# A change to a kernel

A Trainium2 kernel in raw Bass. Each change is traced through the code before it is run; then its result is given, and at the end why.

## The inputs

The reference program's inputs, by name, type and shape:

~~~text
L0_attn_x: float32 [4, 512, 128]
L0_attn_Wq: float32 [128, 128]
L0_attn_Wk: float32 [128, 128]
L0_attn_Wv: float32 [128, 128]
L0_attn_Wp: float32 [128, 128]
L0_attn_bp: float32 [128]
L0_attn_conv_w: float32 [128, 3]
L0_attn_conv_b: float32 [128]
L0_ffn_Wqkv: float32 [6, 128, 3072]
L0_ffn_q_scale: float32 [6, 64]
L0_ffn_k_scale: float32 [6, 64]
L0_ffn_Wo: float32 [6, 1024, 128]
L0_ffn_ln_g: float32 [6, 128]
L0_ffn_ln_b: float32 [6, 128]
L0_ffn_W1: float32 [6, 128, 682]
L0_ffn_b1: float32 [6, 682]
L0_ffn_W2: float32 [6, 341, 128]
L0_ffn_b2: float32 [6, 128]
L1_attn_Wq: float32 [128, 128]
L1_attn_Wk: float32 [128, 128]
L1_attn_Wv: float32 [128, 128]
L1_attn_Wo: float32 [128, 128]
L1_attn_alibi_slopes: float32 [16]
L1_attn_power: float32 [1]
L1_ffn_w_gate: int32 [384, 128]
L1_ffn_w_up: int32 [384, 128]
L1_ffn_w_down: int32 [128, 384]
~~~

## The kernel

This version passes the check below. Parts that the changes do not touch are left out, as marked.

~~~python
from contextlib import ExitStack
import numpy as np
import concourse.bass as bass
from concourse import mybir
F32 = mybir.dt.float32
BF16 = mybir.dt.bfloat16
I32 = mybir.dt.int32
ALU = mybir.AluOpType
ACT = mybir.ActivationFunctionType
AX = mybir.AxisListType
P = 128
B, N, DIM = 4, 512, 128
TILES = B * N // P
DEPTH, W = 6, 32
# ... lines 15 to 21 left out
def add_and_normalise(nc, tag, sems, before, ident, X, yT, XT, x_dram=None, out_dram=None):
    first, last = yT is None, out_dram is not None
    with ExitStack() as ctx:
# ... lines 25 to 32 left out
        rounds = [r for r in (0, 1) if not (first and r == 0) and not (last and r == 1)]
        per = len(rounds)
        def wait(eng, name, value):
            eng.wait_ge(sems[name], before[name] + value)
        with nc.Block() as block:
            @block.sync
            def _(sp):
# ... lines 40 to 43 left out
                if last:
# ... lines 45 to 49 left out
            def _(pe):
# ... lines 51 to 55 left out
                if not last:
# ... lines 57 to 62 left out
            def _(act):
# ... lines 64 to 72 left out
                if not last:
                    for b in range(B):
                        wait(act, "x_turned", b + 1)
                        act.activation(XT[:, b, 1:1 + N], ps_x[:, b, :], ACT.Copy).then_inc(sems["xt_out"], 1)
            @block.vector
            def _(dve):
                dve.memset(eps[:, :], LN_EPS).then_inc(sems["eps_set"], 1)
                if not last:
# ... lines 81 to 83 left out
                for b in range(B):
                    for r in rounds:
# ... lines 86 to 98 left out
                        mean = mv[:, r, 4 * b:4 * b + 4, 0:1].broadcast_to([P, 4, DIM])
# ... lines 100 to 105 left out
                        dve.tensor_tensor(t[:, b, :, :], t[:, b, :, :],
                                          rs[:, r, 4 * b:4 * b + 4].unsqueeze(2).broadcast_to([P, 4, DIM]),
                                          ALU.mult).then_inc(sems["scaled"], 1)
                        if not r:
                            wait(dve, "scaled", n)
                            dve.tensor_tensor(X[:, b, :, :], X[:, b, :, :], t[:, b, :, :], ALU.add).then_inc(sems["added"], 1)
        for name, count in (("loaded", 16 * B * first), ("y_turned", B * (not first)), ("stat", 4 * B * per), ("aggr", 4 * B * per),
                            ("lned", B * per), ("rstd", B * per), ("centred", B * per), ("scaled", B * per),
                            ("added", B * (not first)), ("x_turned", B * (not last)), ("stored", 16 * B * last),
                            ("eps_set", 1), ("xt_out", B * (not last))):
            before[name] += count
# ... lines 117 to 120 left out
def linear_attention(nc, w, XT, YT):
    with ExitStack() as ctx:
        sb = lambda name, shape, dt=F32: ctx.enter_context(nc.sbuf_tensor("la_" + name, shape, dt))
        ps = lambda name, shape, dt=F32: ctx.enter_context(nc.psum_tensor("la_" + name, shape, dt))
        sem = lambda name: ctx.enter_context(nc.semaphore("la_" + name))
# ... lines 126 to 140 left out
        with nc.Block() as block:
# ... lines 142 to 168 left out
            def _(act):
                act.wait_ge(loaded, 80)
                def work(b):
                    act.wait_ge(kv_proj, b + 1)
                    act.activation(v1[:, :, 0:DIM], ps_kv[:, :, DIM:], ACT.Copy).then_inc(v_out, 1)
# ... lines 174 to 184 left out
            def _(dve):
                dve.memset(v1[:, :, DIM:], 1.0).then_inc(ones_set, 1)
                dve.wait_ge(loaded, 80)
                def work(b):
# ... lines 189 to 198 left out
                    dve.tensor_scalar(conv[:, :], x[:, 0:N], vec[:, 0:1], vec[:, 3:4], ALU.mult, ALU.add).then_inc(convd, 1)
                    for k in (1, 2):
                        dve.wait_ge(convd, b * 3 + k)
                        dve.scalar_tensor_tensor(out=conv[:, :], in0=x[:, k:k + N], scalar=vec[:, k:k + 1], in1=conv[:, :],
                                                 op0=ALU.mult, op1=ALU.add).then_inc(convd, 1)
                    dve.wait_ge(exped, b + 1)
                    dve.scalar_tensor_tensor(out=phi_k[:, :, :], in0=ps_kv[:, :, 0:DIM], scalar=0.0,
                                             in1=neg[:, 1, :].rearrange("p (t c) -> p t c", t=4),
                                             op0=ALU.max, op1=ALU.add).then_inc(phi, 1)
                    dve.scalar_tensor_tensor(out=phi_q[:, :], in0=ps_q[:, :], scalar=0.0, in1=neg[:, 0, :],
                                             op0=ALU.max, op1=ALU.add).then_inc(phi, 1)
# ... lines 210 to 219 left out
                    dve.tensor_tensor(mix[:, :], mix[:, :], conv[:, :], ALU.add).then_inc(mixed, 1)
                over_elements(dve, work)
def windowed_attention_stack(nc, w, XT):
    with ExitStack() as ctx:
        sb = lambda name, shape, dt=F32: ctx.enter_context(nc.sbuf_tensor(name, shape, dt))
        ps = lambda name, shape, dt=F32: ctx.enter_context(nc.psum_tensor(name, shape, dt))
        sem = lambda name: ctx.enter_context(nc.semaphore(name))
# ... lines 227 to 229 left out
        w_down = sb("w_down", [P, 3, DIM])
        qk_gain = sb("qk_gain", [P, 4])
        ffn_vec = sb("ffn_vec", [P, 9])
        cos_t = sb("cos_t", [P, 2, N])
        sin_t = sb("sin_t", [P, 2, N])
        head_ones = sb("head_ones", [P, P])
        mean_ones = sb("mean_ones", [P, P])
        ident16 = sb("ident16", [P, P], BF16)
        mask16 = sb("mask16", [P, N], BF16)
        xs = sb("xs", [P, N])
        tab_c = sb("tab_c", [P, 2, 2, N])
        tab_s = sb("tab_s", [P, 2, 2, N])
        sq = sb("sq", [P, 2, 2, N])
        sqs = sb("sqs", [P, 2, N])
        raw = sb("raw", [P, 2, 2, N])
        rn = sb("rn", [P, 2, N])
        qkn = sb("qkn", [P, 2, 2, N])
        qkc = sb("qkc", [P, 2, 2, N])
        qkr = sb("qkr", [P, 2, 2, N])
        pair = sb("pair", [P, 2, 2, 2, W + N])
        prob = sb("prob", [P, 16, 2, W])
        probT = sb("probT", [P, 16, 2, W])
        band = sb("band", [P, 2, 16, 5 * W])
        smax = sb("smax", [P, 16])
        ssum = sb("ssum", [P, 16])
        srec = sb("srec", [P, 16])
        v_sb = sb("v_sb", [P, 4, 4, 256])
        o_sb = sb("o_sb", [P, 8, N])
        x1 = sb("x1", [P, 1 + N])
        xs2 = sb("xs2", [P, N])
        cen = sb("cen", [P, N])
        cen2 = sb("cen2", [P, N])
        rstd = sb("rstd", [P, N])
        xn = cen2
        hid = sb("hid", [P, 3, N])
        eps_b = sb("eps_b", [P, 2])
        ps_qk = ps("ps_qk", [P, 2, N])
        ps_s = ps("ps_s", [P, 2, N])
        ps_n = ps("ps_n", [P, 2, N])
        ps_w = ps("ps_w", [P, 2, N])
        head_w = [sem(f"head_w{s}") for s in range(4)]
        gain_w = sem("gain_w")
        wo_w, up_w, down_w, vec_w = sem("wo_w"), sem("up_w"), sem("down_w"), sem("vec_w")
        const_w = sem("const_w")
        zeroed = sem("zeroed")
        xs_ready = sem("xs_ready")
        qk_proj = sem("qk_proj")
        squared = sem("squared")
        raw_out = sem("raw_out")
        sq_added = sem("sq_added")
        norm_summed = sem("norm_summed")
        norm_ln = sem("norm_ln")
        rnorm = sem("rnorm")
        tables = sem("tables")
        normed = sem("normed")
        turned = sem("turned")
        rotated = sem("rotated")
        paired = [sem("paired0"), sem("paired1")]
        scored = sem("scored")
        maxed = sem("maxed")
        shifted = sem("shifted")
        exped = sem("exped")
        summed = sem("summed")
        recipd = sem("recipd")
# ... lines 294 to 299 stand in the diff
        o_out = sem("o_out")
        wo_done = sem("wo_done")
        x1_done = sem("x1_done")
        xs2_done = sem("xs2_done")
        mean_done = sem("mean_done")
        cen_done = sem("cen_done")
        cen2_done = sem("cen2_done")
        var_done = sem("var_done")
        var_ln = sem("var_ln")
        rstd_done = sem("rstd_done")
        xn_half = sem("xn_half")
        xn_done = sem("xn_done")
        up_done = sem("up_done")
        gelu_done = sem("gelu_done")
        hid_done = sem("hid_done")
        down_done = sem("down_done")
        x_done = sem("x_done")
        def live(i, s, lag):
            return not isinstance(i, int) or 0 <= 4 * i + s - lag < GROUPS
        def tail_live(i):
            return not isinstance(i, int) or 0 <= i - 2 < STEPS
        def upto(i, s, lag, per=1, part=None):
            part = per if part is None else part
            if isinstance(i, int):
                n = 4 * i + s - lag
                if n < 0:
                    return None
                if n >= GROUPS:
                    return per * GROUPS
                return per * n + part
            return i * (4 * per) + (per * (s - lag) + part)
        def step(i, lag, per=1, part=None):
            part = per if part is None else part
            if isinstance(i, int):
                k = i - lag
                if k < 0:
                    return None
                return per * min(k, STEPS - 1) + part if k < STEPS else per * STEPS
            return i * per + (part - per * lag)
        def wait(eng, s, value):
            if value is not None:
                eng.wait_ge(s, value)
        def layer_of(i, lag=0):
            return (i - lag) // 4 + 1 if isinstance(i, int) else ((i - lag) >> 2) + 1
        def run(eng, slots):
            for i in (0, 1):
                slots(i)
            with eng.Fori(2, STEPS) as i:
                slots(i)
            for i in (STEPS, STEPS + 1):
                slots(i)
        with nc.Block() as block:
            @block.sync
            def _(sp):
                def after(s, value):
                    if value is not None:
                        sp.wait_ge(s, value)
                        sp.wait_ge(zeroed, 4)
                def load_group(layer, s):
                    sp.dma_start(w_qkv[:, s, :], w["w_qkv"][layer, s]).then_inc(head_w[s], 16)
                def load_rest(layer, used=None):
                    after(wo_done, used)
                    sp.dma_start(w_o[:, :, :], w["w_o"][layer]).then_inc(wo_w, 16)
                    after(up_done, None if used is None else used * 6)
# ... lines 364 to 369 left out
                def pair_up(n, s):
                    par = s % 2
                    after(rotated, n + 1)
                    for h in range(4):
                        for half in range(2):
                            to = 64 * (h % 2) + 32 * half
                            sp.dma_start(pair[to:to + 32, par, :, h // 2, W:],
                                         qkr[32 * h:32 * h + 32, :, half, :]).then_inc(paired[par], 16)
                sp.wait_ge(zeroed, 4)
# ... lines 379 to 389 left out
                def layer_steps(layer):
                    for b in range(4):
                        i = layer * 4 + b
                        for s in range(4):
                            if not isinstance(layer, int) or i + s > 0:
                                pair_up(i * 4 + (s - 1), s - 1)
                            if b == 3 and (not isinstance(layer, int) or layer < DEPTH - 1):
                                after(v_proj, i * 8 + (2 * s + 2))
                                load_group(layer + 1, s)
                                if s == 3:
                                    after(tables, i + 1)
                                    load_gain(layer + 1)
                        if b == 1 and (not isinstance(layer, int) or layer > 0):
                            load_rest(layer, layer * 4)
                layer_steps(0)
                with sp.Fori(1, DEPTH - 1) as layer:
                    layer_steps(layer)
                layer_steps(DEPTH - 1)
                pair_up(GROUPS - 1, 3)
                sp.wait_ge(x_done, B + STEPS)
            @block.tensor
            def _(pe):
                pe.wait_ge(const_w, 96)
                def project_qk(i, s, x):
                    if x:
                        wait(pe, raw_out, upto(i, s, 0, 2, 1))
                    else:
                        if s == 0:
                            wait(pe, xs_ready, step(i, 0))
                        pe.wait_ge(head_w[s], layer_of(i) * 16)
                        wait(pe, raw_out, upto(i, s, 1, 2))
                    for half in range(2):
                        c = (2 * x + half) * P
                        mm = pe.matmul(ps_qk[:, half, :], w_qkv[:, s, c:c + P], xs[:, :], start=True, stop=True)
                    mm.then_inc(qk_proj, 1)
                def project_v(i, s):
                    wait(pe, v_out, upto(i, s, 1, 2))
                    last = (x1_done, cen_done, var_ln, hid_done)[s]
                    wait(pe, last, step(i, 2, 3) if s == 3 else step(i, 2))
                    for k in range(2):
                        for t in (2 * k, 2 * k + 1):
                            mm = pe.matmul(ps_w[:, k, (t % 2) * 256:(t % 2) * 256 + 256],
                                           xs[:, t * P:t * P + P], w_qkv[:, s, 512:768],
                                           start=(t % 2 == 0), stop=True, skip_group_check=True)
                        mm.then_inc(v_proj, 1)
                def sum_norms(i, s):
                    for x in range(2):
                        wait(pe, sq_added, upto(i, s, 0, 2, x + 1))
                        wait(pe, o_out, upto(i, s, 4, 2, x + 1))
                        pe.matmul(ps_n[:, x, :], head_ones[:, :], sqs[:, x, :],
                                  start=True, stop=True).then_inc(norm_summed, 1)
                def score(i, s):
                    par = s % 2
                    wait(pe, shifted, upto(i, s, 3))
                    if isinstance(i, int):
                        pe.wait_ge(paired[par], 128 * ((4 * i + s - 2) // 2 + 1))
                    else:
                        pe.wait_ge(paired[par], i * 256 + 128 * ((s - 2) // 2 + 1))
                    for e in range(2):
                        pe.matmul(ps_s[:, e, :], ident16[:, :], mask16[:, :], start=True, stop=False,
                                  skip_group_check=True)
                    for t in range(4):
                        for p in range(2):
                            for wd in range(4):
                                for e in range(2):
                                    r = slice(64 * e, 64 * e + 64)
                                    tok = P * t + W * wd
                                    c = (2 * t + p) * 2 * W
                                    mm = pe.matmul(ps_s[W * wd:W * wd + W, e, c:c + 2 * W],
                                                   pair[r, par, 0, p, W + tok:2 * W + tok],
                                                   pair[r, par, 1, p, tok:tok + 2 * W],
                                                   start=False, stop=True, skip_group_check=True)
                    mm.then_inc(scored, 1)
# ... lines 463 to 468 stand in the diff
                        for t in range(4):
                            width = min(5 * W, N - P * t)
                            for e in range(2):
                                mm = pe.matmul(ps_n[64 * e:64 * e + 64, p, P * t:P * t + width],
                                               v_sb[:, s, t, (2 * p + e) * 64:(2 * p + e) * 64 + 64],
                                               band[:, par, e * 8 + 2 * t + p, 0:width],
                                               start=(t == 0), stop=(t == 3), skip_group_check=True)
                        mm.then_inc(pv_done, 1)
                def attn_out(i):
                    wait(pe, o_out, upto(i, 0, 5, 2))
                    pe.wait_ge(wo_w, layer_of(i, 2) * 16)
                    wait(pe, v_out, upto(i, 0, 1, 2))
                    before = step(i, 3)
                    wait(pe, x_done, None if before is None else before + B)
                    for c in range(8):
                        mm = pe.matmul(ps_w[:, 0, :], w_o[:, c, :], o_sb[:, c, :], start=(c == 0), stop=(c == 7))
                    mm.then_inc(wo_done, 1)
                def mean(i):
                    wait(pe, xs2_done, step(i, 2))
                    wait(pe, v_out, upto(i, 1, 1, 2))
                    pe.matmul(ps_w[:, 0, :], mean_ones[:, :], xs2[:, :], start=True, stop=True).then_inc(mean_done, 1)
                def variance(i):
                    wait(pe, cen2_done, step(i, 2))
                    wait(pe, v_out, upto(i, 1, 0, 2))
                    pe.matmul(ps_w[:, 0, :], mean_ones[:, :], cen2[:, :], start=True, stop=True).then_inc(var_done, 1)
                def up(i):
                    wait(pe, xn_done, step(i, 2))
                    pe.wait_ge(up_w, layer_of(i, 2) * 16)
                    wait(pe, v_out, upto(i, 2, 0, 2))
                    for k, (gate, c) in enumerate(((1, 0), (1, 1), (0, 0), (0, 1), (1, 2), (0, 2))):
                        m = min(P, INNER2 - P * c)
                        if k in (2, 3):
                            wait(pe, gelu_done, step(i, 2, 3, k - 1))
                        elif k in (4, 5):
                            wait(pe, hid_done, step(i, 2, 3, k - 3))
                        f = gate * INNER2 + P * c
                        pe.matmul(ps_w[0:m, k % 2, :], w_up[:, f:f + m], xn[:, :],
                                  start=True, stop=True).then_inc(up_done, 1)
                def down(i):
                    wait(pe, hid_done, step(i, 2, 3))
                    pe.wait_ge(down_w, layer_of(i, 2) * 16)
                    wait(pe, v_out, upto(i, 3, 0, 2))
                    for c in range(3):
                        m = min(P, INNER2 - P * c)
                        mm = pe.matmul(ps_w[:, 0, :], w_down[0:m, c, :], hid[0:m, c, :], start=(c == 0), stop=(c == 2))
                    mm.then_inc(down_done, 1)
                def slots(i):
                    for s in range(4):
                        tail = tail_live(i)
                        if tail and s == 0:
                            attn_out(i)
                        if tail and s == 1:
                            mean(i)
                        if live(i, s, 0):
                            project_qk(i, s, 0)
                        if live(i, s, 4):
                            values(i, s)
                        if live(i, s, 0):
                            project_qk(i, s, 1)
                            project_v(i, s)
                        if live(i, s, 2):
                            score(i, s)
                        if live(i, s, 0):
                            sum_norms(i, s)
                        if tail and s == 1:
                            variance(i)
                        if tail and s == 2:
                            up(i)
                        if tail and s == 3:
                            down(i)
                run(pe, slots)
            @block.scalar
            def _(act):
                act.wait_ge(zeroed, 4)
                def shift_in(i, step_index):
                    b = i % 4 if isinstance(i, int) else i & 3
                    act.wait_ge(x_done, i + 1)
                    if not isinstance(i, int) or i > 0:
                        act.wait_ge(v_proj, i * 8)
                    act.activation(xs[0:64, :], XT[0:64, b, 1:1 + N], ACT.Copy)
                    act.activation(xs[64:128, :], XT[64:128, b, 0:N], ACT.Copy).then_inc(xs_ready, 1)
                def squares(i, s, x):
                    wait(act, sq_added, upto(i, s, 1, 2, x + 1))
                    wait(act, qk_proj, upto(i, s, 0, 2, x + 1))
                    act.activation(sq[:, x, :, :], ps_qk[:, :, :], ACT.Square).then_inc(squared, 1)
                    wait(act, normed, upto(i, s, 1, 2, x + 1))
                    act.activation(raw[:, x, :, :], ps_qk[:, :, :], ACT.Copy).then_inc(raw_out, 1)
                def values_out(i, s):
                    if s == 0:
                        wait(act, wo_done, step(i, 2))
                    for p in range(2):
                        wait(act, pv_done, upto(i, s, 4, 2, p + 1))
                        act.activation(o_sb[:, 2 * s + p, :], ps_n[:, p, :], ACT.Copy).then_inc(o_out, 1)
                def v_copy(i, s):
                    for k in range(2):
                        wait(act, v_proj, upto(i, s, 0, 2, k + 1))
                        act.activation(v_sb[:, s, 2 * k:2 * k + 2, :], ps_w[:, k, :], ACT.Copy).then_inc(v_out, 1)
                def rnorms(i, s):
                    wait(act, norm_summed, upto(i, s, 0, 2))
                    wait(act, normed, upto(i, s, 1, 2))
                    act.activation(rn[:, :, :], ps_n[:, :, :], ACT.Ln, bias=eps_b[:, 0:1], scale=2.0 ** 32).then_inc(norm_ln, 1)
# ... lines 570 to 587 stand in the diff
                    last.then_inc(banded, 1)
                def shift_mid(i):
                    wait(act, x1_done, step(i, 2))
                    act.activation(xs2[0:64, :], x1[0:64, 1:1 + N], ACT.Copy)
                    act.activation(xs2[64:128, :], x1[64:128, 0:N], ACT.Copy).then_inc(xs2_done, 1)
                def centred_square(i):
                    wait(act, cen_done, step(i, 2))
                    wait(act, up_done, step(i, 3, 6))
                    act.activation(cen2[:, :], cen[:, :], ACT.Square).then_inc(cen2_done, 1)
                def rstds(i):
                    wait(act, var_done, step(i, 2))
                    act.activation(rstd[:, :], ps_w[:, 0, :], ACT.Ln, bias=eps_b[:, 1:2]).then_inc(var_ln, 1)
                    wait(act, var_ln, step(i, 2))
                    act.activation(rstd[:, :], rstd[:, :], ACT.Exp, scale=-0.5).then_inc(rstd_done, 1)
                def gelus(i):
                    pe_chunk = (0, 1, 4)
                    for c in range(3):
                        m = min(P, INNER2 - P * c)
                        wait(act, up_done, step(i, 2, 6, pe_chunk[c] + 1))
                        act.activation(hid[0:m, c, :], ps_w[0:m, pe_chunk[c] % 2, :], ACT.Gelu,
                                       bias=ffn_vec[0:m, 5 + c:6 + c]).then_inc(gelu_done, 1)
                def slots(i):
                    tail = tail_live(i)
                    for s in range(4):
                        if s == 0 and live(i, 0, 0):
# ... lines 613 to 618 stand in the diff
                            squares(i, s, 1)
                        if tail and s == 0:
                            shift_mid(i)
                        if tail and s == 1:
                            centred_square(i)
                        if live(i, s, 0):
                            v_copy(i, s)
                        if live(i, s, 3):
# ... lines 627 to 634 stand in the diff
                            wait(act, vec_w, layer_of(i, 2) * 16)
                            gelus(i)
                            act.preload_act_table_set("natural_log_exp_and_others")
                act.preload_act_table_set("natural_log_exp_and_others")
                run(act, slots)
            @block.vector
            def _(dve):
                dve.memset(pair[:, :, :, :, 0:W], 0.0).then_inc(zeroed, 1)
                dve.memset(x1[:, 0:1], 0.0).then_inc(zeroed, 1)
                dve.memset(eps_b[:, 1:2], LN_EPS).then_inc(x_done, B)
                dve.memset(eps_b[:, 0:1], 2.0 ** -62).then_inc(zeroed, 1)
                dve.memset(band[:, :, :, :], 0.0).then_inc(zeroed, 1)
                dve.wait_ge(zeroed, 4)
                def normalise(i, s):
                    wait(dve, rotated, upto(i, s, 2))
                    wait(dve, rnorm, upto(i, s, 1))
                    for x in range(2):
                        r = rn[:, x:x + 1, :].broadcast_to([P, 2, N])
                        dve.scalar_tensor_tensor(out=qkn[:, x, :, :], in0=r, scalar=RN_CAP, in1=raw[:, x, :, :],
                                                 op0=ALU.min, op1=ALU.mult).then_inc(normed, 1)
                def turn(i, s):
                    wait(dve, normed, upto(i, s, 1, 2))
                    if (s - 1) % 4 == 0:
                        wait(dve, tables, step(i, 0))
                    flat = lambda a: a[:, :, :, :].rearrange("p x h n -> p (x h n)")
                    dve.tensor_tensor(flat(qkc), flat(qkn), flat(tab_c), ALU.mult).then_inc(turned, 1)
                    dve.tensor_tensor(flat(qkn), flat(qkn), flat(tab_s), ALU.mult).then_inc(turned, 1)
                def maxima(i, s):
                    wait(dve, scored, upto(i, s, 2))
                    view = ps_s[:, :, :].rearrange("p e (c k) -> p (e c) k", k=2 * W)
                    dve.tensor_reduce(smax[:, :], view, AX.X, ALU.max).then_inc(maxed, 1)
                    wait(dve, maxed, upto(i, s, 2))
                    wait(dve, flipped, upto(i, s, 3))
                    dve.tensor_tensor(prob[:, :, :, :].rearrange("p c w k -> p c (w k)"), view,
                                      smax[:, :].unsqueeze(2).broadcast_to([P, 16, 2 * W]),
                                      ALU.subtract).then_inc(shifted, 1)
                def sums(i, s):
                    wait(dve, exped, upto(i, s, 3))
                    dve.tensor_reduce(ssum[:, :], prob[:, :, :, :].rearrange("p c w k -> p c (w k)"), AX.X, ALU.add).then_inc(summed, 1)
                    wait(dve, summed, upto(i, s, 3))
                    wait(dve, scaled, upto(i, s, 4))
                    dve.reciprocal(srec[:, :], ssum[:, :]).then_inc(recipd, 1)
# ... lines 677 to 682 stand in the diff
                    tail = tail_live(i)
                    for s in range(4):
                        bj = (i - 2) % 4 if isinstance(i, int) else (i - 2) & 3
                        if live(i, s, 1):
                            normalise(i, s)
                        if tail and s == 0:
                            wait(dve, wo_done, step(i, 2))
                            dve.tensor_tensor(x1[:, 1:1 + N], XT[:, bj, 1:1 + N], ps_w[:, 0, :], ALU.add).then_inc(x1_done, 1)
                        if tail and s == 1:
                            wait(dve, mean_done, step(i, 2))
                            dve.tensor_tensor(cen[:, :], xs2[:, :], ps_w[:, 0, :], ALU.subtract).then_inc(cen_done, 1)
                        if tail and s == 2:
                            wait(dve, rstd_done, step(i, 2))
                            dve.wait_ge(vec_w, layer_of(i, 2) * 16)
                            dve.scalar_tensor_tensor(out=xn[:, :], in0=cen[:, :], scalar=ffn_vec[:, 0:1], in1=rstd[:, :],
                                                     op0=ALU.mult, op1=ALU.mult).then_inc(xn_half, 1)
                            wait(dve, xn_half, step(i, 2))
                            dve.tensor_scalar(xn[:, :], xn[:, :], ffn_vec[:, 1:2], None, ALU.add).then_inc(xn_done, 1)
                        if live(i, s, 3):
                            sums(i, s)
                        if live(i, s, 1):
                            turn(i, s)
                        if live(i, s, 3):
                            flip(i, s)
                        if live(i, s, 2):
                            maxima(i, s)
                        if tail and s == 2:
                            chunk = (2, 3, 5)
                            for c in range(3):
                                m = min(P, INNER2 - P * c)
                                wait(dve, up_done, step(i, 2, 6, chunk[c] + 1))
                                wait(dve, gelu_done, step(i, 2, 3, c + 1))
                                dve.scalar_tensor_tensor(out=hid[0:m, c, :], in0=ps_w[0:m, chunk[c] % 2, :],
                                                         scalar=ffn_vec[0:m, 2 + c:3 + c], in1=hid[0:m, c, :],
                                                         op0=ALU.add, op1=ALU.mult).then_inc(hid_done, 1)
                        if tail and s == 3:
                            wait(dve, down_done, step(i, 2))
                            dve.scalar_tensor_tensor(out=XT[:, bj, 1:1 + N], in0=ps_w[:, 0, :], scalar=ffn_vec[:, 8:9],
                                                     in1=x1[:, 1:1 + N], op0=ALU.add, op1=ALU.add).then_inc(x_done, 1)
                run(dve, slots)
# ... lines 723 to 728 stand in the diff
                            g = qk_gain[:, 2 * x + half:2 * x + half + 1]
                            pool.tensor_scalar(tab_c[:, x, half, :], cos_t[:, x, :], g, 1.0, ALU.mult, ALU.mult)
                            last = pool.tensor_scalar(tab_s[:, x, half, :], sin_t[:, x, :], g,
                                                      -1.0 if half else 1.0, ALU.mult, ALU.mult)
                    last.then_inc(tables, 1)
                def add_squares(i, s):
                    wait(pool, norm_summed, upto(i, s, 1, 2))
                    for x in range(2):
                        wait(pool, squared, upto(i, s, 0, 2, x + 1))
                        pool.tensor_tensor(sqs[:, x, :], sq[:, x, 0, :], sq[:, x, 1, :], ALU.add).then_inc(sq_added, 1)
                def add_turned(i, s):
                    wait(pool, turned, upto(i, s, 1, 2))
                    wait(pool, scored, upto(i, s, 3))
                    if isinstance(i, int):
                        if 4 * i + s >= 2:
                            pool.wait_ge(paired[s % 2], 128 * ((4 * i + s - 2) // 2 + 1))
                    else:
                        pool.wait_ge(paired[s % 2], i * 256 + 128 * ((s - 2) // 2 + 1))
                    pool.tensor_tensor(qkr[:, :, 0, :], qkc[:, :, 0, :], qkn[:, :, 1, :], ALU.add)
                    pool.tensor_tensor(qkr[:, :, 1, :], qkc[:, :, 1, :], qkn[:, :, 0, :], ALU.add).then_inc(rotated, 1)
                def scale_probs(i, s):
                    wait(pool, recipd, upto(i, s, 3))
# ... lines 751 to 756 stand in the diff
                            scale_probs(i, s)
                        if live(i, s, 0):
                            add_squares(i, s)
                        if s == 0 and live(i, 0, 0):
                            pool.wait_ge(gain_w, layer_of(i) * 16)
                        if live(i, s, 1):
# ... lines 763 to 768 stand in the diff
        sb = lambda name, shape, dt=F32: ctx.enter_context(nc.sbuf_tensor("pa_" + name, shape, dt))
        ps = lambda name, shape, dt=F32: ctx.enter_context(nc.psum_tensor("pa_" + name, shape, dt))
        sem = lambda name: ctx.enter_context(nc.semaphore("pa_" + name))
        wq, wk = sb("wq", [P, 16, 32]), sb("wk", [P, 16, 32])
        wv = sb("wv", [P, DIM])
        wo = sb("wo", [P, 4, DIM])
        dist = sb("dist", [P, N])
        slopes, power = sb("slopes", [P, 16]), sb("power", [P, 1])
        cst = sb("cst", [P, 4])
        row8 = sb("row8", [P, P])
        tick = sb("tick", [P, 16])
        eps6 = sb("eps6", [P, 1])
        x = sb("x", [P, N])
        v_pad = sb("v_pad", [P, 4, 16, 32])
        qT, kT = sb("qT", [P, 2, N]), sb("kT", [P, 2, N])
        z = sb("z", [P, 4, 4, N])
        a = sb("a", [P, 4, 4, N])
        pk = sb("pk", [P, 4, 4, N])
        masked_w = sb("masked_w", [P, 3 * P])
        rd, o_raw = sb("rd", [P, N]), sb("o_raw", [P, N])
        oT = sb("oT", [P, 4, N])
        ps_s = ps("ps_s", [P, 4, N])
        ps_p = ps("ps_p", [P, N])
        ps_o = ps("ps_o", [P, 2, N])
        ps_d = ps("ps_d", [P, N])
        names = ("loaded", "zeroed", "filled", "set_up", "x_in", "v_proj", "v_out", "q_proj", "k_proj", "q_out", "k_out",
                 "scored", "zd", "masked", "relud", "absd", "lned", "subd", "exped", "valued", "capped", "o_copied",
                 "den_ln", "den_r", "spread", "o_out", "projected", "y_out")
        (loaded, zeroed, filled, set_up, x_in, v_proj, v_out, q_proj, k_proj, q_out, k_out,
         scored, zd, masked, relud, absd, lned, subd, exped, valued, capped, o_copied,
         den_ln, den_r, spread, o_out, projected, y_out) = map(sem, names)
        UNITS = 16
        def live(b, u):
            return not isinstance(b, int) or 0 <= UNITS * b + u < UNITS * B
        def live_group(b, g):
            return live(b, 4 * g)
        def unit_wait(eng, s, b, u, per=1, part=None):
            part = per if part is None else part
            if live(b, u):
                eng.wait_ge(s, b * (UNITS * per) + (per * u + part))
        def group_wait(eng, s, b, g):
            if not isinstance(b, int) or 4 * b + g >= 0:
                eng.wait_ge(s, b * 4 + (g + 1))
        def over_slots(eng, slot):
            for u in range(UNITS):
                slot(0, u)
            with eng.Fori(1, B) as b:
                for u in range(UNITS):
                    slot(b, u)
            for u in range(10):
                slot(B, u)
        with nc.Block() as block:
            @block.sync
            def _(sp):
                sp.wait_ge(zeroed, 3)
                with nc.allow_non_contiguous_dma(reason="32-byte runs of head columns, once"):
                    sp.dma_start(wq[:, :, 0:8], w["pa_wq"].rearrange("c (h d) -> c h d", d=8)).then_inc(loaded, 16)
                    sp.dma_start(wk[:, :, 0:8], w["pa_wk"].rearrange("c (h d) -> c h d", d=8)).then_inc(loaded, 16)
                    for c in range(4):
                        sp.dma_start(wo[32 * c:32 * c + 8, :, :],
                                     w["pa_wo"].rearrange("(g c d) o -> c d g o", c=4, d=8)[c]).then_inc(loaded, 16)
                sp.dma_start(wv[:, :], w["pa_wv"]).then_inc(loaded, 16)
                sp.dma_start(dist[:, :], w["pa_dist"]).then_inc(loaded, 16)
                sp.dma_start(slopes[:, :], w["pa_slopes"]).then_inc(loaded, 16)
# ... lines 833 to 835 left out
            def _(pe):
# ... lines 837 to 856 left out
                def score(b, u):
# ... lines 858 to 861 left out
                    for c in range(4):
                        r = slice(32 * c, 32 * c + 32)
# ... lines 864 to 893 left out
                def slot(b, u):
                    if live(b, u):
# ... lines 896 to 906 left out
                    if live(b, u - 4):
# ... lines 908 to 912 left out
            def _(act):
# ... lines 914 to 919 left out
                def q_copy(b, g):
# ... lines 921 to 923 left out
                    act.activation(qT[:, g % 2, :], ps_p[:, :], ACT.Copy, scale=16.0 / 8.0 ** 0.5).then_inc(q_out, 1)
                def k_copy(b, g):
                    group_wait(act, k_proj, b, g)
                    act.activation(kT[:, g % 2, :], ps_p[:, :], ACT.Copy).then_inc(k_out, 1)
                def v_copy(b):
                    act.wait_ge(v_proj, b + 1)
                    unit_wait(act, valued, b, -1)
                    act.activation(v_pad[:, :, :, 0:8],
                                   ps_p[:, :].rearrange("p (t h d) -> p t h d", t=4, d=8), ACT.Copy).then_inc(v_out, 1)
# ... lines 933 to 943 left out
                def sums_out(b, g):
                    group_wait(act, capped, b, g)
                    group_wait(act, o_out, b, g - 1)
                    act.activation(o_raw[:, :], ps_o[:, g % 2, :], ACT.Copy).then_inc(o_copied, 1)
# ... lines 948 to 950 left out
                def slot(b, u):
                    if live(b, u):
# ... lines 953 to 960 left out
                    if u == 8 and live_group(b, -1):
                        act.wait_ge(projected, b)
                        act.activation(YT[:, b - 1, 1:1 + N], ps_d[:, :], ACT.Copy).then_inc(y_out, 1)
                    if live(b, u - 1):
                        logs(b, u - 1)
                    if live(b, u - 3):
# ... lines 967 to 971 left out
            def _(dve):
                dve.memset(wq[:, :, :], 0.0).then_inc(zeroed, 1)
                dve.memset(wk[:, :, :], 0.0).then_inc(zeroed, 1)
                dve.memset(wo[:, :, :], 0.0).then_inc(zeroed, 1)
                dve.memset(v_pad[:, :, :, :], 0.0).then_inc(zeroed, 1)
                dve.memset(masked_w[:, :], 1.0).then_inc(zeroed, 1)
                dve.memset(cst[:, 1:2], 10000.0).then_inc(set_up, 1)
                dve.wait_ge(zeroed, 5)
# ... lines 980 to 986 left out
                def cap(b, g):
                    unit_wait(dve, valued, b, 4 * g + 3)
                    group_wait(dve, spread, b, g - 1)
                    dve.tensor_scalar(rd[:, :], ps_o[:, g % 2, :], 1e-6, 1e-30, ALU.add, ALU.max).then_inc(capped, 1)
# ... lines 991 to 997 left out
                def parts(b, u):
# ... lines 999 to 1002 left out
                    dve.tensor_tensor(z[:, ring, :, 0:n], z[:, ring, :, 0:n], a[:, ring, :, 0:n], ALU.add).then_inc(absd, 1)
# ... lines 1004 to 1008 left out
                def slot(b, u):
                    if u % 4 == 0 and live_group(b, (u - 8) // 4):
                        cap(b, (u - 8) // 4)
                    if live(b, u):
                        negated(b, u)
                    if live(b, u - 1):
# ... lines 1015 to 1017 left out
                    if u == 12 and live(b, u):
# ... lines 1019 to 1023 left out
            def _(pool):
# ... lines 1025 to 1035 left out
                def slot(b, u):
                    if live(b, u):
                        mask(b, u)
                    if live(b, u - 2):
                        subtract(b, u - 2)
                over_slots(pool, slot)
def swiglu(nc, w, XT, YT):
    chunks = HIDDEN // P
    with ExitStack() as ctx:
        sb = lambda name, shape, dt=F32: ctx.enter_context(nc.sbuf_tensor("sg_" + name, shape, dt))
        ps = lambda name, shape, dt=F32: ctx.enter_context(nc.psum_tensor("sg_" + name, shape, dt))
        sem = lambda name: ctx.enter_context(nc.semaphore("sg_" + name))
# ... lines 1048 to 1054 left out
        with nc.Block() as block:
# ... lines 1056 to 1077 left out
            def _(act):
                def work(b):
# ... lines 1080 to 1083 left out
                    act.activation(YT[:, b, 1:1 + N], ps_y[:, :], ACT.Copy).then_inc(y_out, 1)
# ... lines 1085 to 1097 left out
def build(nc, a, out):
    with ExitStack() as ctx:
# ... lines 1100 to 1109 left out
        sems = {name: ctx.enter_context(nc.semaphore("ln_" + name)) for name in (
            "loaded", "y_turned", "stat", "aggr", "lned", "rstd", "centred", "scaled", "added", "x_turned", "stored",
            "eps_set", "xt_out")}
        before = dict.fromkeys(sems, 0)
        tok = lambda d: d.rearrange("b (k p) c -> b p k c", p=P)
        add_and_normalise(nc, "_0", sems, before, ident, X, None, XT, x_dram=tok(a["x"]))
        with nc.sbuf_tensor("YT_a", [P, B, N + 2], F32) as YT:
            linear_attention(nc, a, XT, YT)
            add_and_normalise(nc, "_1", sems, before, ident, X, YT, XT)
        windowed_attention_stack(nc, a, XT)
        with nc.sbuf_tensor("YT_b", [P, B, N + 2], F32) as YT:
            add_and_normalise(nc, "_2", sems, before, ident, X, XT, YT)
            power_attention(nc, a, YT, XT)
            add_and_normalise(nc, "_3", sems, before, ident, X, XT, YT)
            swiglu(nc, a, YT, XT)
            add_and_normalise(nc, "_4", sems, before, ident, X, XT, None, out_dram=tok(out))
def rotary():
# ... lines 1127 to 1131 left out
    scale = base[None, :] ** ((t - N // 2) / f(W // 2))[:, None]
# ... lines 1133 to 1136 left out
def constants():
    i = np.arange(P)
    f = np.float32
    q, key = np.meshgrid(i % W, np.arange(2 * W), indexing="ij")
    ok = (q <= key) & (key <= q + W)
    first = ok & ~((i[:, None] < W) & (key < W))
    m = np.stack([first, first, *[ok] * 6], 1)
    cos, sin = rotary()
    return {
        "ident": np.eye(P, dtype=f),
        "ident16": np.eye(P).astype(mybir.dt.np(BF16)),
        "head_ones": (i[:, None] // W == i[None, :] // W).astype(f),
# ... lines 1149 to 1195 left out
~~~

## The check

Each version is built for the chip and then run in the instruction-level simulator with its race detector on. The run must end, and the outputs must be finite and agree with the reference within bounds. A version can fail by a data race, a semaphore race, a deadlock, NaN or inf, wrong values, a read of memory that it has not written, or a refusal by the build. The simulator fills memory that was never written with NaN and refuses most reads of bytes that still belong to an earlier tile.

## Change 1, to the kernel above

~~~diff
--- before.py
+++ after.py
@@ -294,6 +294,7 @@
         scaled = sem("scaled")
         flipped = sem("flipped")
         banded = sem("banded")
+        band_own = sem("band_own")
         v_proj = sem("v_proj")
         v_out = sem("v_out")
         pv_done = sem("pv_done")
@@ -463,6 +464,7 @@
                 def values(i, s):
                     par = s % 2
                     wait(pe, banded, upto(i, s, 4))
+                    wait(pe, band_own, upto(i, s, 4))
                     wait(pe, norm_ln, upto(i, s, 1))
                     wait(pe, o_out, upto(i, s, 5, 2))
                     for p in range(2):
@@ -570,18 +572,15 @@
                     wait(act, norm_ln, upto(i, s, 0))
                     act.activation(rn[:, :, :], rn[:, :, :], ACT.Exp, scale=-0.5).then_inc(rnorm, 1)
                 def exps(i, s):
-                    wait(act, shifted, upto(i, s, 2))
+                    wait(act, shifted, upto(i, s, 3))
                     act.activation(prob[:, :, :, :], prob[:, :, :, :], ACT.Exp).then_inc(exped, 1)
                 def bands(i, s):
                     par = (s - 3) % 2
                     wait(act, flipped, upto(i, s, 3))
                     wait(act, pv_done, upto(i, s, 5, 2))
-                    for wd in range(4):
-                        rows = slice(W * wd, W * wd + W)
-                        act.activation(band[rows, par, :, W * wd:W * wd + W], probT[rows, :, 1, :], ACT.Copy)
-                        if wd:
-                            before = slice(W * wd - W, W * wd)
-                            act.activation(band[before, par, :, W * wd:W * wd + W], probT[rows, :, 0, :], ACT.Copy)
+                    for wd in range(1, 4):
+                        act.activation(band[W * wd - W:W * wd, par, :, W * wd:W * wd + W],
+                                       probT[W * wd:W * wd + W, :, 0, :], ACT.Copy)
                     for e in range(2):
                         last = act.activation(band[96:128, par, 8 * e:8 * e + 6, 4 * W:5 * W],
                                               probT[0:32, 8 * e + 2:8 * e + 8, 0, :], ACT.Copy)
@@ -613,6 +612,8 @@
                             shift_in(i, i)
                         if live(i, s, 0):
                             squares(i, s, 0)
+                        if live(i, s, 3):
+                            exps(i, s)
                         if live(i, s, 4):
                             values_out(i, s)
                         if live(i, s, 0):
@@ -627,8 +628,6 @@
                             bands(i, s)
                         if live(i, s, 0):
                             rnorms(i, s)
-                        if live(i, s, 2):
-                            exps(i, s)
                         if tail and s == 1:
                             rstds(i)
                         if tail and s == 2:
@@ -677,6 +676,7 @@
                 def flip(i, s):
                     wait(dve, scaled, upto(i, s, 3))
                     wait(dve, banded, upto(i, s, 4))
+                    wait(dve, band_own, upto(i, s, 4))
                     dve.transpose(probT[:, :, :, :].rearrange("p c w k -> p (c w k)"),
                                   prob[:, :, :, :].rearrange("p c w k -> p (c w k)")).then_inc(flipped, 1)
                 def slots(i):
@@ -723,6 +723,7 @@
             @block.gpsimd
             def _(pool):
                 pool.wait_ge(const_w, 96)
+                pool.wait_ge(zeroed, 4)
                 def make_tables(i):
                     for x in range(2):
                         for half in range(2):
@@ -751,6 +752,19 @@
                     view = prob[:, :, :, :].rearrange("p c w k -> p c (w k)")
                     pool.tensor_tensor(view, view, srec[:, :].unsqueeze(2).broadcast_to([P, 16, 2 * W]),
                                        ALU.mult).then_inc(scaled, 1)
+                def bands(i, s):
+                    par = (s - 3) % 2
+                    wait(pool, pv_done, upto(i, s, 5, 2))
+                    wait(pool, rotated, upto(i, s, 1))
+                    if s == 0:
+                        wait(pool, tables, step(i, 0))
+                    wait(pool, flipped, upto(i, s, 3))
+                    pool.tensor_tensor(band[0:W, par, :, 0:W], probT[0:W, :, 1, :],
+                                       pair[0:W, 0, 0, 0, 0:W].unsqueeze(1).broadcast_to([W, 16, W]), ALU.add)
+                    for wd in range(1, 4):
+                        rows = slice(W * wd, W * wd + W)
+                        last = pool.tensor_copy(band[rows, par, :, W * wd:W * wd + W], probT[rows, :, 1, :])
+                    last.then_inc(band_own, 1)
                 def slots(i):
                     for s in range(4):
                         if live(i, s, 3):
@@ -763,6 +777,9 @@
                             add_turned(i, s)
                         if s == 0 and live(i, 0, 0):
                             make_tables(i)
+                        if live(i, s, 3):
+                            bands(i, s)
+                        wait(pool, band_own, upto(i, s, 3))
                 run(pool, slots)
 def power_attention(nc, w, XT, YT):
     with ExitStack() as ctx:
~~~

### Trace

1. Hunks in order.
 - Semaphore `band_own` is new.
 - PE `values` gains a wait on `band_own`.
 - ACT `exps` moves from lag 2 to lag 3. ACT `bands` loses the diagonal copies of `band` and keeps the off-diagonal ones for wd 1 to 3.
 - ACT `slots`: the `exps` call goes from after `rnorms` to after `squares(i, s, 0)`.
 - DVE `flip` gains a wait on `band_own`.
 - Pool waits `zeroed` 4 at its start.
 - Pool gains `bands`: one add and three copies from `probT` into `band`, with waits on `pv_done`, `rotated`, `tables`, `flipped`.
 - Pool `slots` calls it under `live(i, s, 3)`, then waits on `band_own`.

2. `band_own` counting. With t = 4i+s, Pool increments once per group t-3, by `last.then_inc(band_own, 1)`. Group 0 is at (0,3) and brings it to 1. `values` at (1,0) has `upto(1,0,4)` = 1, as does `flip` at (1,0), which handles group 1. In the loop at (2,0), Pool handles group 5, and its own closing wait is i*4+(0-3)+1 = 6, the sixth increment. `flip` there asks for 5. After the last group every `upto` clamps to GROUPS, and `live(i,s,3)` has issued exactly GROUPS calls. Pool's closing wait also runs when `bands` was not called: early it is None, late it is GROUPS. One engine alone increments, so no other increment can meet a wait. Counts agree.

3. Does the moved `exps` keep its group? Before, lag 2 in both call and wait; now lag 3 in both, so n = t-3. `shifted` for t-3 comes from `maxima` in DVE slot t-1. `sums` in slot t waits `exped`, `upto(i, s, 3)`, the same group. At (0,3) all three name 1. On `prob`: `maxima` for t-2 rewrites it after `flipped` of t-3, so after exp, sum, scaling and transpose; `exps` for t-2 then runs in slot t+1. No overlap remains.

4. Does the move put Exp under the wrong table set? `gelus(i)` is followed by `act.preload_act_table_set("natural_log_exp_and_others")` in the same tail branch, before the next slot's `exps`. The Trainium skill lists exp and ln in that set. Closed.

5. Is there a cycle in slot t?
 - ACT: `squares(t,0)` needs `sq_added` t-1, the first `qk_proj` and `normed` of t-1. DVE supplies `normed` first thing, from `rnorm` t-1 and `rotated` t-2, both of slot t-1. Then `exps(t-3)` needs only slot t-1 work.
 - DVE: before `sums` stands the tail. At s=0 it needs `wo_done`, from PE's `attn_out`; at s=1 `mean_done`, which needs `xs2_done` from ACT slot s=0; at s=2 `rstd_done`, from ACT slot s=1. None needs Pool slot t. Then `sums` meets `exped`, and gives `recipd`.
 - Pool: `scale_probs(t-3)` runs, then `add_squares(t)`, needing `squares(t,1)`. ACT reaches that after `values_out(t-4)`, needing PE `values(t-4)`, needing `band_own` t-4 from Pool slot t-1. No circle.
 - DVE: `turn(t-1)`, then `flip(t-3)` with `scaled` t-3, `banded` and `band_own` t-4. Pool `add_turned(t-1)` needs `turned`; Pool `bands(t-3)` then needs `flipped`, which depends on no later Pool work.

6. The `tables` wait at s=0. `make_tables(i)` comes just before `bands` in Pool's program, and the wait is `step(i,0)` = i+1: at i=1, 2; in the loop, i+1; at i=STEPS, clamped to STEPS, with STEPS calls made. DVE's `turn` at s=1 needs `tables`, already issued in s=0. `rotated` with `upto(i,s,1)` names the `add_turned` just issued, or GROUPS after the last. Both are met.

7. Who else touches the bytes of `band`? Group t-3 uses `par = (s-3)%2`, last read by `values` for t-5. Pool waits `pv_done` to 2(t-5)+2, both halves: at (1,1), group 2, n=0 gives 2, raised by PE at (1,0). ACT and Pool write one `par` at once: on rows 32 to 63 Pool takes columns 32 to 63 and ACT columns 64 to 95; on rows 96 to 127 Pool takes 96 to 127 and ACT 128 to 159; on rows 0 to 31 Pool takes 0 to 31, ACT 32 to 63. The rectangles are disjoint. The initial memset of `band` is one of the four `zeroed` increments, all from DVE (pair, x1, eps_b column 0, band), and Pool now waits for all four.

8. `probT` has two readers. Pool and ACT both wait `flipped`; the next `flip` waits both completion semaphores. Closed.

9. The new read `pair[0:W, 0, 0, 0, 0:W]`: who writes it? The DVE memset, as zero, before `zeroed` 4. Every `pair_up` DMA writes columns `W:`, so these 32 columns stay zero and unraced. Adding zero preserves the probabilities.

10. Legality. `probT[0:W, :, 1, :]` is [32,16,32]; `pair` slice [32,32] becomes [32,1,32] and broadcasts to [32,16,32]; the output matches. All are F32 SBUF, starting at partition 0; the copies start at 32, 64, 96 on both sides. No PSUM operand reaches Pool.

11. Does one increment cover four Pool instructions? The Trainium skill's GPSIMD page says consecutive Pool instructions are no barrier between Q7 cores, and the four lie on cores 0-1, 2-3, 4-5, 6-7. On silicon the last copy's completion need not by itself promise the first's. The page does say an instruction completes only when all eight cores have signalled, idle cores sending a dummy request, and each core takes its instructions in turn, so core 0 answers the fourth after its share of the first. That closes the increment. No Pool instruction here reads another's output in `band`.

12. Values: the removed ACT copies put `probT[rows, :, 1, :]` on the diagonal for wd 0 to 3; Pool writes the same four blocks. Off-diagonal and `4*W` blocks stay, and `last.then_inc(banded, 1)` stays with its producer.

13. Weighing: no fault was met. The riskiest access is Pool's diagonal write to `band` against PE's read; `wait(pe, band_own, upto(i, s, 4))` closes it one way and `wait(pool, pv_done, upto(i, s, 5, 2))` the other. Some doubt stays over step 11's ordering as the detector sees it. The forecast is a pass.

Verdict before the run: it passes the check (chance of passing: 87 in 100).

### Result

The version passed the check.

## Why change 1 passed

A near version failed with a data race:

~~~text
RaceCondition: Serialization hazard (Pool instruction with Q7 core 2 reading SBUF partitions 32-47 then Pool instruction with Q7 core 0 reading SBUF partitions 32-47): the earlier instruction is Pool instruction #28 and engine Pool is only synchronized with Pool instructions through #24 when the current instruction issues; two Q7 cores both reading, or both writing, the same 16 SBUF partitions at the same time can corrupt data and hang the Pool engine (seen on trn2 hardware). Make the Pool engine wait for the earlier instruction's completion before it issues the current one.
Earlier instruction:
[cut]
~~~

From that version to this one:

~~~diff
--- before.py
+++ after.py
@@ -756,4 +756,7 @@
                     par = (s - 3) % 2
                     wait(pool, pv_done, upto(i, s, 5, 2))
+                    wait(pool, rotated, upto(i, s, 1))
+                    if s == 0:
+                        wait(pool, tables, step(i, 0))
                     wait(pool, flipped, upto(i, s, 3))
                     pool.tensor_tensor(band[0:W, par, :, 0:W], probT[0:W, :, 1, :],
@@ -773,8 +776,9 @@
                         if live(i, s, 1):
                             add_turned(i, s)
+                        if s == 0 and live(i, 0, 0):
+                            make_tables(i)
                         if live(i, s, 3):
                             bands(i, s)
-                        if s == 0 and live(i, 0, 0):
-                            make_tables(i)
+                        wait(pool, band_own, upto(i, s, 3))
                 run(pool, slots)
 def power_attention(nc, w, XT, YT):
~~~

The easiest place to break is Pool's change of start partition. In a Pool compute instruction the Q7 cores are counted from the operand's start partition, so `probT[rows, :, 1, :]` at start 32 has core 0 on partitions 32-47. A full 128-partition Pool instruction has core 2 there. The message supplies the rule that two Q7 cores both reading, or both writing, the same 16 partitions must not overlap.

Inside `bands` the near version waited only on `pv_done` and `flipped` before the copies. Through `scaled`, `flipped` covers `scale_probs`, but neither wait covers the two `add_squares` and two `add_turned` instructions issued after it. The message fits: Pool synchronised through #24, earlier instruction #28, four later. Likely #28 is the second `add_turned` add; the message does not name it.

`wait(pool, rotated, upto(i, s, 1))` now covers those four. At s == 0, `make_tables` moves ahead of `bands`, and `wait(pool, tables, step(i, 0))` covers its eight full-width instructions. In the other direction, `wait(pool, band_own, upto(i, s, 3))` ends the slot, so the next full-width instruction cannot meet a copy still running on core 0 or 1. Inside `bands` all four instructions use cores 0 and 1 on different partitions, so no two cores share a group.

In the earlier kernel the printed Pool compute instructions all start at partition 0, with one map throughout.

The trace in hindsight. The forecast was right, but the real risk was not closed. Step 11 is false: "the four lie on cores 0-1, 2-3, 4-5, 6-7". Counted from starts 0, 32, 64 and 96, all four run on cores 0-1. It compared the four only with one another, not with the full-width Pool instructions around them.

Step 6 showed that the `rotated` and `tables` waits are met, and step 2 that the closing `band_own` wait is; no step says what they protect. Step 13 put the risk at PE's read of `band`, which the near run's message does not concern. The pass settles step 13's doubt about the detector for this simulator run; the chip is not run.

To carry over. When Pool instructions starting at partition 32, 64 or 96 join a stream of full-width ones, map cores from each operand's start, and look for a completion wait at both changes of map.
